# A change to a kernel

A Trainium2 kernel in Tile. Each change is traced through the code before it is run; then its result is given, and at the end why.

## The inputs

From the reference program:

~~~python
kernel_name = 'mk_adj_resnorm_d1_adj_256_054488'
def setup_inputs(seed: int = 0):
    np.random.seed(seed)
    _w = jnp.asarray
    def _rec_inputs():
        import jax
        import jax.numpy as jnp
        _gk = jax.random.key(seed)
        x = -7.109e-05 + 0.9999 * jax.random.normal(jax.random.fold_in(_gk, 1), (8, 2048, 256), jnp.float32)
        _a = jax.random.bernoulli(jax.random.fold_in(_gk, 2), 0.00390625, (2048, 2048))
        _a = jnp.logical_or(_a, jnp.swapaxes(_a, -1, -2))
        _a = jnp.logical_or(_a, jnp.eye(2048, dtype=bool))
        adj = _a.astype(jnp.int32)
        return x, adj
    x, adj = _rec_inputs()
    def _L0_gnn_setup():
        import jax, jax.numpy as jnp
        import numpy as np
        EPS = 1e-05
        def _layernorm(x, g, b):
            mu = jnp.mean(x, axis=-1, keepdims=True)
            var = jnp.mean(jnp.square(x - mu), axis=-1, keepdims=True)
            return (x - mu) * jax.lax.rsqrt(var + EPS) * g + b
        key = jax.random.key(seed)
        ks = jax.random.split(key, 8)
        F, N, C, H = (4096, 64, 256, 8)
        x = jax.random.normal(ks[0], (F, N, C), dtype=jnp.float32)
        adj = jax.random.randint(ks[1], (N, N), 0, 2, dtype=jnp.int32)
        adj = jnp.maximum(adj, jnp.eye(N, dtype=jnp.int32))
        s = 1.0 / np.sqrt(C)
        w_qkv = jax.random.normal(ks[2], (C, 3 * C), dtype=jnp.float32) * s
        w1 = jax.random.normal(ks[3], (C, C), dtype=jnp.float32) * s
        b1 = jnp.zeros((C,), dtype=jnp.float32)
        w2 = jax.random.normal(ks[4], (C, C), dtype=jnp.float32) * s
        b2 = jnp.zeros((C,), dtype=jnp.float32)
        ln1_g = jnp.ones((C,), jnp.float32)
        ln1_b = jnp.zeros((C,), jnp.float32)
        ln2_g = jnp.ones((C,), jnp.float32)
        ln2_b = jnp.zeros((C,), jnp.float32)
        return {'x': x, 'adj': adj, 'w_qkv': w_qkv, 'ln1_g': ln1_g, 'ln1_b': ln1_b, 'ln2_g': ln2_g, 'ln2_b': ln2_b, 'w1': w1, 'b1': b1, 'w2': w2, 'b2': b2}
    _L0_gnn_all = _L0_gnn_setup()
    _L0_gnn_in = {k: v for k, v in _L0_gnn_all.items() if k in ('w_qkv', 'ln1_g', 'ln1_b', 'ln2_g', 'ln2_b', 'w1', 'b1', 'w2', 'b2', )}
    del _L0_gnn_all
    return {
        "x": x,
        "adj": adj,
        "L0_gnn_w_qkv": _L0_gnn_in["w_qkv"],
        "L0_gnn_ln1_g": _L0_gnn_in["ln1_g"],
        "L0_gnn_ln1_b": _L0_gnn_in["ln1_b"],
        "L0_gnn_ln2_g": _L0_gnn_in["ln2_g"],
        "L0_gnn_ln2_b": _L0_gnn_in["ln2_b"],
        "L0_gnn_w1": _L0_gnn_in["w1"],
        "L0_gnn_b1": _L0_gnn_in["b1"],
        "L0_gnn_w2": _L0_gnn_in["w2"],
        "L0_gnn_b2": _L0_gnn_in["b2"],
    }
~~~

## The kernel

This version passes the check below. Parts that the changes do not touch are left out, as marked.

~~~python
import math
from collections import deque
from contextlib import ExitStack
import concourse.bass as bass
import concourse.tile as tile
from concourse import mybir
from concourse._compat import with_exitstack
from concourse.masks import make_identity
F32 = mybir.dt.float32
BF16 = mybir.dt.bfloat16
I32 = mybir.dt.int32
I8 = mybir.dt.int8
F8 = mybir.dt.float8e5
AF = mybir.ActivationFunctionType
ALU = mybir.AluOpType
AX = mybir.AxisListType
P = 128
H = 8
D = 32
CH = 512
EPS = 1e-5
SUM_MIN = 1e-25
SUM_MAX = 1e19
BANK, MORE, WAIT, TURNED, ROOM, INPUTS = -1, -2, -3, -4, -5, -10
STEP, UNIT, TURN, KEPT = 2200, 1024, 1400, 2200
MASKED = -57344.0
CODE = -5.0
BIG = 2.0 ** 64
LOWEST = -3.0e38
def stats(nc, small, t, mhalf):
    st = small.tile([P, nc.vector.BN_STATS_DIM], F32, name="st")
    nc.vector.bn_stats(st, t)
    mv = small.tile([P, nc.vector.BN_AGGR_DIM], F32, name="mv")
    nc.vector.bn_aggr(mv, st)
    rs = small.tile([P, 1], F32, name="rs")
    nc.gpsimd.tensor_scalar(rs, mv[:, 1:2], EPS, 1.0, op0=ALU.add, op1=ALU.mult)
    nc.gpsimd.tensor_tensor(rs, rs, mhalf, ALU.pow)
    return mv, rs
def in_columns(nc, out, lhsT, rhs, start, stop):
    for r in range(0, P, D):
        nc.tensor.matmul(out[r:r + D], lhsT[:, r:r + D], rhs, start=start, stop=stop)
def normalize(nc, dst, t, mv, rs):
    nc.vector.tensor_scalar(dst, t, mv[:, 0:1], rs, op0=ALU.subtract, op1=ALU.mult)
@with_exitstack
def fast_path(ctx, tc, cst, x, adj, out, RS):
    nc = tc.nc
    F, N, C = x.shape
    NCK, TPC, MB = N // CH, CH // P, N // P
    LD = 3
    dp = ctx.enter_context(tc.tile_pool(name="dp", bufs=1, space=bass.MemoryType.DRAM))
    mkp = ctx.enter_context(tc.tile_pool(name="mkp", bufs=MB // 2 + 1))
    ld = ctx.enter_context(tc.tile_pool(name="ld", bufs=LD))
    kp = ctx.enter_context(tc.tile_pool(name="kp", bufs=3 * NCK - 1))
    qp = ctx.enter_context(tc.tile_pool(name="qp", bufs=4))
    vp = ctx.enter_context(tc.tile_pool(name="vp", bufs=3 * NCK - 1))
    pp = ctx.enter_context(tc.tile_pool(name="pp", bufs=12))
    work = ctx.enter_context(tc.tile_pool(name="work", bufs=1))
    yp = ctx.enter_context(tc.tile_pool(name="yp", bufs=2))
    op = ctx.enter_context(tc.tile_pool(name="op", bufs=1))
    small = ctx.enter_context(tc.tile_pool(name="small", bufs=4))
    ps_s = [ctx.enter_context(tc.tile_pool(name=f"ps_s{i}", bufs=1, space=bass.MemoryType.PSUM)) for i in range(3)]
    ps_x = [ctx.enter_context(tc.tile_pool(name=f"ps_x{i}", bufs=1, space=bass.MemoryType.PSUM)) for i in range(2)]
    ctx.enter_context(tc.manual_schedule())
    ident, identb, wqkv, w1s, w2s = cst["ident"], cst["identb"], cst["wqkv"], cst["w1s"], cst["w2s"]
    state = {"pair": 0, "side": None, "turn": 0, "turned": False, "holder": None, "tails": 0, "credit": 0}
    def columns(out, lhsT, rhs, start, stop):
        state["credit"] -= 4 * out.shape[-1]
        in_columns(nc, out, lhsT, rhs, start, stop)
    def transposes(ps, src, ident=ident):
        state["credit"] -= TURN
        for j, s in enumerate(src):
            nc.tensor.transpose(ps[:, j * P:(j + 1) * P], s, ident)
    def score_pair():
        i = state["pair"]
        state["pair"] = (i + 1) % 3
        return ps_s[i].tile([P, 2, CH], F32, name=f"s{i}")
    def bank(dt=F32):
        shape = [P, CH] if dt == F32 else [P, 2, CH]
        if state["side"] is not None:
            i = 1 - state["side"]
            return ps_x[i].tile(shape, dt, name=f"x{i}")
        i = state["turn"]
        state["turn"] = (i + 1) % 5
        pool = ps_s[i] if i < 3 else ps_x[i - 3]
        return pool.tile(shape, dt, name=f"s{i}" if i < 3 else f"x{i - 3}")
    live = [None] * LD
    def take(shape, dt):
        live.pop(0)
        live.append(ld.tile(shape, dt, name="in"))
        return live[-1]
    def give(t):
        live[:] = [None if u is t else u for u in live]
    MD = dp.tile([NCK, MB // 2, P, 2 * CH // 4], I32, name="md")
    MK, MADE, spare = {}, {(qc, b) for qc in range(2) for b in range(MB)}, deque()
    def words(mask):
        return mask.rearrange("p b q -> p (b q)").bitcast(I32)
    def mask_piece(t, qc, k):
        MK[t, qc, k] = mkp.tile([P, 2, CH], F8, name="mask")
        return MK[t, qc, k]
    def mask_blocks(qc, mc, cv, to=None):
        for half in range(2):
            yield BANK
# ... lines 103 to 114 left out
    def mask_job(n):
        while not spare:
            yield 1
        part = spare.popleft()
        qc, b = divmod(n + 2 * MB, MB)
        col = part.bitcast(I32).rearrange("p (j m) -> p j m", j=TPC)
        nc.sync.dma_start(col, adj[qc * CH:(qc + 1) * CH, b * P:(b + 1) * P].rearrange("(j p) m -> p j m", p=P))
        yield 3
        cv = part.bitcast(BF16)[:, 0:CH]
        nc.scalar.copy(cv, part.bitcast(I32))
        yield 1
        yield BANK
        ps = bank(BF16)[:, 0, :]
        state["credit"] -= TURN // 2
        for j in range(TPC):
            nc.tensor.transpose(ps[:, j * P:(j + 1) * P], cv[:, j * P:(j + 1) * P], identb)
        m = part[:, CH // 2:3 * CH // 4].bitcast(F8)
        nc.vector.tensor_scalar(m.bitcast(I8), ps, 0.0, CODE, op0=ALU.is_le, op1=ALU.mult)
        yield 1
        nc.sync.dma_start(MD[qc, b // 2, :, b % 2 * P:(b % 2 + 1) * P], m.bitcast(I32))
        MADE.add((qc, b))
        yield 3
        if n < MB or any(part is u for u in parts[0:2]):
            spare.append(part)
    def load_mask(f, qc, k):
        nc.sync.dma_start(words(mask_piece(f, qc, k)), MD[qc, k])
    QT, KT, V, XT = {}, {}, {}, {}
    XD = [dp.tile([NCK, P, 2, CH], F32, name=f"xd{f}") for f in range(F)]
    def queries(f, c, xT):
        for g in range(2):
            yield from channels(QT, qp, "qT", (f, c, g), xT, g * P)
    def turn_rows(xc, xT):
        for a in range(2):
            yield BANK
            ps = bank()
            transposes(ps, [xc[:, j, a * P:(a + 1) * P] for j in range(TPC)])
            nc.scalar.copy(xT[:, a, :], ps)
    def turn(f, c):
        yield INPUTS - 2
        xc, xT = take([P, TPC, C], F32), take([P, 2, CH], F32)
        nc.sync.dma_start(xc, x[f, c * CH:(c + 1) * CH, :].rearrange("(j p) c -> p j c", p=P))
        yield 5
        yield from turn_rows(xc, xT)
        give(xc)
        yield 1
        nc.sync.dma_start(XD[f][c], xT)
        XT[f, c] = xT
        give(xT)
    def channels(store, pool, name, key, xT, k0):
        yield BANK
        ps = bank()
        for a in range(2):
            if a:
                yield MORE
            columns(ps, wqkv[:, a, k0:k0 + P], xT[:, a, :], start=(a == 0), stop=(a == 1))
        store[key] = pool.tile([P, CH], F32, name=name)
        nc.scalar.copy(store[key], ps)
    def reload(f, c):
        while (f, c) not in XT:
            yield 1
        yield INPUTS - 1
        xT = take([P, 2, CH], F32)
        nc.sync.dma_start(xT, XD[f][c])
        yield 5
        return xT
    def project(f, c, g, xT=None):
        if xT is None:
            xT = yield from reload(f, c)
            while len(KT) < (2 * f + g) * NCK + c:
                yield 1
        yield from channels(KT, kp, "kT", (f, c, g), xT, C + g * P)
        yield BANK
        ps = bank()
        for j in range(TPC):
            if j:
                yield MORE
            for a in range(2):
                columns(ps[:, j * P:(j + 1) * P], xT[:, a, j * P:(j + 1) * P],
                        wqkv[:, a, 2 * C + g * P:2 * C + (g + 1) * P], start=(a == 0), stop=(a == 1))
        v = vp.tile([P, TPC, P], F32, name="v")
        nc.scalar.copy(v, ps.rearrange("p (j c) -> p j c", c=P))
        V[f, c, g] = v
        give(xT)
    PT, O, OT, RC, DT = {}, {}, {}, {}, {}
    def scores(item):
        f, qc, g, mb = item
        pt = PT[item] = pp.tile([P, 4, CH], F32, name="p")
        ps2 = [score_pair() for _ in range(2)]
        for half in (1, 0):
            for j in range(2):
                r = D * (2 * half + j)
                nc.tensor.matmul(ps2[half][:, j, :], KT[f, mb // TPC, g][r:r + D, (mb % TPC) * P:(mb % TPC + 1) * P],
                                 QT[f, qc, g][r:r + D, :], start=True, stop=True)
        for half, ps in enumerate(ps2):
            nc.vector.tensor_tensor(pt[:, 2 * half:2 * half + 2, :], ps,
                                    MK[f, qc, mb // 2][:, mb % 2, None, :].to_broadcast([P, 2, CH]), ALU.add)
    def exponentials(item):
        nc.scalar.activation(PT[item], PT[item], AF.Exp, scale=1.0 / math.sqrt(D))
    LAST = MB - 1
    def values(item):
        f, qc, g, mb = item
        grp = (f, qc, g)
        if mb == 0:
            i = state["side"]
            O[grp] = ps_x[i].tile([P, CH], F32, name=f"x{i}")
        for h in range(4):
            r = D * h
            nc.tensor.matmul(O[grp][r:r + D, :], V[f, mb // TPC, g][:, mb % TPC, r:r + D], PT[item][:, h, :],
                             start=(mb == 0), stop=(mb == LAST))
        if mb == LAST:
            OT[grp] = op.tile([P, CH], F32, name=f"oT{g}")
            nc.scalar.copy(OT[grp], O.pop(grp))
    POOLED = (0, 3, 6, 8, 10, 12, 14)
    MOVED = ((1, 4, 7, 11), (2, 5, 9, 13))
    ALONE = 15
    ENDED = MB - 5
    SUM = 4
    def add_up(item):
        f, qc, g, mb = item
        for chain in MOVED:
            if mb in chain[1:] and not ((f, qc, g) == items[-1][:3] and mb >= ENDED):
                nc.gpsimd.dma_start(PT[f, qc, g, chain[0]], PT.pop(item), accum_op=ALU.add)
        if mb in POOLED[1:] and not ((f, qc, g) == items[-1][:3] and mb >= ENDED):
            first = PT[f, qc, g, POOLED[0]]
            nc.gpsimd.tensor_tensor(first, first, PT.pop(item), ALU.add)
    def norm(t, per=1):
        mv = small.tile([P, TPC, nc.vector.BN_AGGR_DIM], F32, name="mv")
        for j in range(TPC):
            st = small.tile([P, nc.vector.BN_STATS_DIM], F32, name="st")
            nc.vector.bn_stats(st, t[:, j, :])
            nc.vector.bn_aggr(mv[:, j, :], st)
            if j % per == per - 1:
                yield 1
        rs = small.tile([P, TPC], F32, name="rs")
        nc.gpsimd.tensor_scalar(rs, mv[:, :, 1], EPS, 1.0, op0=ALU.add, op1=ALU.mult)
        nc.gpsimd.tensor_tensor(rs, rs, cst["mhalf"], ALU.pow)
        nb = small.tile([P, TPC], F32, name="nb")
        nc.gpsimd.tensor_tensor(nb, mv[:, :, 0], rs, ALU.mult)
        nc.gpsimd.tensor_scalar(nb, nb, -1.0, 1.0, op0=ALU.mult, op1=ALU.mult)
        yield 2
        for j in range(TPC):
            nc.scalar.activation(t[:, j, :], t[:, j, :], AF.Identity, bias=nb[:, j:j + 1], scale=rs[:, j:j + 1])
            if j % per == per - 1:
                yield 1
    def rows(v):
        return v[:, None, :].to_broadcast([P, TPC, C])
    def denominator(f, qc, g, ready):
        grp = (f, qc, g)
        blocks = [ALONE, MOVED[0][0], POOLED[0], MOVED[1][0]]
        late = {2: ready - 1, 3: ready}
        if (f, qc, g) == items[-1][:3]:
            blocks = [POOLED[0], 11, 12, MOVED[0][0], 13, 14, MOVED[1][0], 15]
            late = {n: len(items) - k for n, k in ((2, 2), (3, 1), (4, 1), (5, 0), (6, 0), (7, 0))}
        yield BANK
        ps = bank()
        for n, block in enumerate(blocks):
            if n:
                yield MORE
            while state["now"] < late.get(n, 0):
                yield WAIT
            term = PT.pop((f, qc, g, block))
            state["credit"] -= 4 * CH
            for h in range(4):
                r = D * h
                nc.tensor.matmul(ps[r:r + D, :], cst["halves"][:, g, :], term[:, h, :], start=(n == 0), stop=(n == len(blocks) - 1))
        if g == 0:
            DT[f, qc] = op.tile([P, CH], F32, name="dT")
            nc.scalar.copy(DT[f, qc], ps)
            return
        dT = DT.pop((f, qc))
        nc.vector.tensor_tensor(dT, ps, dT, ALU.add)
        yield 1
        yield BANK
        ps = bank()
        transposes(ps, [dT[:, j::TPC] for j in range(TPC)])
        rc = RC[f, qc] = op.tile([P, TPC, H], F32, name="rc")
        den = ps.rearrange("p (j c) -> p j c", c=P)[:, :, ::D // 2]
        nc.vector.reciprocal(rc, den)
        nc.vector.tensor_tensor(RS[:, 0], RS[:, 0], den, ALU.add)
        nc.vector.tensor_tensor(RS[:, 1], RS[:, 1], den, ALU.min)
        begin = items.index((f, qc, g, LAST)) + SUM + 2
        start(begin, outcome(f, qc) if (f, qc) != (F - 1, NCK - 1) else finish(f, qc), begin)
    def outcome(f, qc):
        yield ROOM
        state["tails"] += 1
        xin = x[f, qc * CH:(qc + 1) * CH, :].rearrange("(p j) c -> p j c", p=P)
        y = yp.tile([P, TPC, C], F32, name="y")
        yield from divide(f, qc, y)
        nc.gpsimd.dma_start(y, xin, accum_op=ALU.add)
        begin = items.index((f, qc, 1, LAST)) + SUM + 2
        if (f, qc) == (F - 1, NCK - 2):
            xb = take([P, TPC, C], F32)
            nc.sync.dma_start(xb, xin)
            start(begin + 8, tail(f, qc, y, xin, 2, xb), begin + 11)
        else:
            start(begin + 10, tail(f, qc, y, xin), begin + 26)
    def divide(f, qc, y):
        rc = RC.pop((f, qc))
        for gg in range(2):
            oT = OT.pop((f, qc, gg))
            yield BANK
            ps = bank()
            transposes(ps, [oT[:, j::TPC] for j in range(TPC)])
            nc.vector.tensor_tensor(y[:, :, gg * P:(gg + 1) * P].rearrange("p j (h d) -> p j h d", d=D),
                                    ps.rearrange("p (j h d) -> p j h d", h=4, d=D),
                                    rc[:, :, gg::2, None].to_broadcast([P, TPC, 4, D]), ALU.mult)
    def tail(f, qc, y, xin, per=1, xb=None):
        yield from norm(y, per)
        yield from feed_forward(y)
        if xb is not None:
            nc.gpsimd.tensor_tensor(xb, xb, rows(cst["be2r"]), ALU.add)
        yield 1
        z = y
        yield from norm(z, per)
        nc.gpsimd.tensor_tensor(z, z, rows(cst["g2r"]), ALU.mult)
        yield 1
        nc.gpsimd.tensor_tensor(z, z, rows(cst["be2r"]) if xb is None else xb, ALU.add)
        yield 1
        if xb is None:
            nc.gpsimd.dma_start(z, xin, accum_op=ALU.add)
            yield 7
        yield from norm(z, per)
        nc.sync.dma_start(out[f, qc * CH:(qc + 1) * CH, :].rearrange("(p j) c -> p j c", p=P), z)
        state["tails"] -= 1
    def half_stats(t):
        mv = small.tile([P, 2, nc.vector.BN_AGGR_DIM], F32, name="mv")
        for j in range(2):
            st = small.tile([P, nc.vector.BN_STATS_DIM], F32, name="st")
            nc.vector.bn_stats(st, t[:, j, :])
            nc.vector.bn_aggr(mv[:, j, :], st)
        rs = small.tile([P, 2], F32, name="rs")
        nc.gpsimd.tensor_scalar(rs, mv[:, :, 1], EPS, 1.0, op0=ALU.add, op1=ALU.mult)
        nc.gpsimd.tensor_tensor(rs, rs, cst["mhalf"][:, 0:2], ALU.pow)
        return mv, rs
    def half_norm(t, mv, rs):
        nb = small.tile([P, 2], F32, name="nb")
        nc.vector.scalar_tensor_tensor(nb, mv[:, :, 0], -1.0, rs, op0=ALU.mult, op1=ALU.mult)
        for j in range(2):
            nc.scalar.activation(t[:, j, :], t[:, j, :], AF.Identity, bias=nb[:, j:j + 1], scale=rs[:, j:j + 1])
    def half_rows(h, y, xr, xb, yT, hT, dst):
        own = slice(2 * h, 2 * h + 2)
        q = slice(2 * h * P, 2 * (h + 1) * P)
        y, xr, xb = y[:, own], xr[:, own], xb[:, own]
        def row2(v):
            return v[:, None, :].to_broadcast([P, 2, C])
        nc.vector.tensor_tensor(y, y, xr, ALU.add)
        if h:
            yield
        found = half_stats(y)
        yield
        half_norm(y, *found)
        nc.gpsimd.tensor_tensor(xr, y, row2(cst["g1r"]), ALU.mult)
        nc.gpsimd.tensor_tensor(xr, xr, row2(cst["be1b2r"]), ALU.add)
        yield
        ps = bank()
        transposes(ps, [y[:, j, a * P:(a + 1) * P] for a in range(2) for j in range(2)])
        for a in range(2):
            nc.scalar.activation(yT[:, a, q], ps[:, a * 2 * P:(a + 1) * 2 * P], AF.Identity,
                                 bias=cst["be1c"][:, a:a + 1], scale=cst["g1c"][:, a:a + 1])
        yield
        ps = bank()
        for d in range(2):
            for a in range(2):
                columns(ps[:, d * 2 * P:(d + 1) * 2 * P], w1s[:, a, d * P:(d + 1) * P], yT[:, a, q], start=(a == 0), stop=(a == 1))
            nc.scalar.activation(hT[:, d, q], ps[:, d * 2 * P:(d + 1) * 2 * P], AF.Relu, bias=cst["b1s"][:, d:d + 1], scale=1.0)
        yield
        ps = bank()
        for j in range(2):
            for d in range(2):
                columns(ps[:, j * C:(j + 1) * C], hT[:, d, (2 * h + j) * P:(2 * h + j + 1) * P], w2s[:, d, :],
                        start=(d == 0), stop=(d == 1))
        z = y
        nc.vector.tensor_tensor(z, ps.rearrange("p (b c) -> p b c", c=C), xr, ALU.add)
        found = half_stats(z)
        yield
        half_norm(z, *found)
        yield
        nc.vector.tensor_tensor(z, z, row2(cst["g2r"]), ALU.mult)
        nc.vector.tensor_tensor(z, z, xb, ALU.add)
        found = half_stats(z)
        yield
        half_norm(z, *found)
        nc.sync.dma_start(dst[:, own], z)
    def finish(f, qc):
        y = yp.tile([P, TPC, C], F32, name="y")
        xr, xb = state["rows"]
        yield from divide(f, qc, y)
        yT, hT = (work.tile([P, 2, CH], F32, name=n) for n in ("turned", "hT"))
        dst = out[f, qc * CH:(qc + 1) * CH, :].rearrange("(p j) c -> p j c", p=P)
        both = [half_rows(h, y, xr, xb, yT, hT, dst) for h in range(2)]
        while both:
            for e in list(both):
                if next(e, both) is both:
                    both.remove(e)
            yield 1
    def feed_forward(y):
        yield TURNED
        state["turned"] = True
        yT = work.tile([P, 2, CH], F32, name="turned")
        for a in range(2):
            yield BANK
            ps = bank()
            transposes(ps, [y[:, j, a * P:(a + 1) * P] for j in range(TPC)])
            nc.scalar.activation(yT[:, a, :], ps, AF.Identity, bias=cst["be1c"][:, a:a + 1], scale=cst["g1c"][:, a:a + 1])
        yield 1
        nc.gpsimd.tensor_tensor(y, y, rows(cst["g1r"]), ALU.mult)
        yield 1
        nc.gpsimd.tensor_tensor(y, y, rows(cst["be1b2r"]), ALU.add)
        hT = work.tile([P, 2, CH], F32, name="hT")
        for d in range(2):
            yield BANK
            ps = bank()
            for a in range(2):
                if a:
                    yield MORE
                columns(ps, w1s[:, a, d * P:(d + 1) * P], yT[:, a, :], start=(a == 0), stop=(a == 1))
            nc.scalar.activation(hT[:, d, :], ps, AF.Relu, bias=cst["b1s"][:, d:d + 1], scale=1.0)
        state["turned"] = False
        yield 1
        z = y
        for jj in range(0, TPC, 2):
            yield BANK
            ps = bank()
            for j in range(jj, jj + 2):
                if j > jj:
                    yield MORE
                for d in range(2):
                    columns(ps[:, (j - jj) * C:(j - jj + 1) * C], hT[:, d, j * P:(j + 1) * P], w2s[:, d, :],
                            start=(d == 0), stop=(d == 1))
            nc.vector.tensor_tensor(z[:, jj:jj + 2, :], ps.rearrange("p (b c) -> p b c", c=C), z[:, jj:jj + 2, :], ALU.add)
    fill = []
    def start(t, gen, due):
        fill.append([t, gen, 1, due])
        fill.sort(key=lambda e: e[3])
    def resume(e, t):
        e[2] = next(e[1], None)
        state["holder"] = e if e[2] in (MORE, WAIT) else None if state["holder"] is e else state["holder"]
        if e[2] is None:
            fill.remove(e)
        elif e[2] > 0:
            e[0] = t + e[2]
    def advance(t, finish=False):
        state["credit"] = min(max(state["credit"], 0) + STEP, KEPT)
        state["now"] = t
        free = not state["holder"]
        def more():
            if state["holder"] and state["holder"][2] == WAIT:
                return False
            due = [e[3] for e in fill if e[2] == BANK and e[0] <= t or e is state["holder"]]
            return finish or state["credit"] >= UNIT or min(due) <= t
        if state["holder"]:
            resume(state["holder"], t)
            while state["holder"] and more():
                resume(state["holder"], t)
        inputs = True
        for e in list(fill):
            while e[2] is not None and e[0] <= t and e is not state["holder"]:
                if e[2] == BANK:
                    if not free or not more():
                        break
                    free = False
                elif e[2] < INPUTS:
                    inputs = inputs and not any(u is not None for u in live[:INPUTS - e[2]])
                    if not inputs:
                        break
                elif e[2] == TURNED and state["turned"] or e[2] == ROOM and state["tails"] == 2:
                    break
                resume(e, t)
            while e is state["holder"] and more():
                resume(e, t)
    items = [(f, qc, g, mb) for f in range(F) for qc in range(NCK) for g in range(2) for mb in range(MB)]
    LEAD = 2
    FRAME = 2 * NCK * MB
    def ask(f, c):
        xT = yield from reload(f, c)
        yield from queries(f, c, xT)
        give(xT)
    NEXT = {1: [(turn, 0)], 2: [(ask, 1)], 20: [(turn, 1)], 34: [(ask, 2)], 40: [(project, 0, 0)], 50: [(turn, 2)],
            60: [(project, 1, 0)], 66: [(ask, 3)], 72: [(turn, 3)], 80: [(project, 2, 0)], 98: [(ask, 0)], 100: [(project, 3, 0)],
            104: [(project, 0, 1)], 108: [(project, 1, 1)], 112: [(project, 2, 1)], 116: [(project, 3, 1)]}
    LATER = {80: [], 100: [(project, 2, 0)], 104: [(project, 3, 0)], 108: [(project, 0, 1)], 112: [(project, 1, 1)],
             116: [(project, 2, 1)], 120: [(project, 3, 1)]}
    def begin():
        todo = deque((qc, c) for qc in range(2) for c in range(NCK))
        rows, cols = [], deque()
        def fetch():
            if todo:
                qc, c = todo.popleft()
                t = pp.tile([P, 4, CH], F32, name="p").bitcast(I32)
                nc.sync.dma_start(t, adj[qc * CH:(qc + 1) * CH, c * CH:(c + 1) * CH].rearrange("(j p) m -> p j m", p=P))
                cols.append((qc, c, t))
        for c in range(NCK):
            rows.append(pp.tile([P, 4, CH], F32, name="p"))
# ... lines 508 to 511 left out
        while cols:
            qc, c, col = cols.popleft()
            if c % 2 == 0:
                two = pp.tile([P, 4, CH], F32, name="p").rearrange("p a q -> p (a q)").bitcast(BF16)
# ... lines 516 to 528 left out
            elif qc == 1:
                yield from project(0, c, 1, xT)
            if qc and c % 2 == 0:
                out4 = take([P, 4, 2, CH], F8)
                give(out4)
            yield from mask_blocks(qc, c, cv, [out4[:, c % 2 * 2 + i] for i in range(2)] if qc else None)
            if (qc, c) == (1, NCK - 1):
                for k in range(LEAD):
                    scores(items[k])
                exponentials(items[0])
    for _ in begin():
        pass
    state["side"] = 0
    n_mask = 0
    both = yp.tile([P, TPC, C], F32, name="y").rearrange("p j c -> p (j c)")
    parts = [kp.tile([P, CH], F32, name="kT"), vp.tile([P, TPC, P], F32, name="v").rearrange("p j c -> p (j c)"),
             both[:, 0:CH], both[:, CH:2 * CH]]
    spare.extend(parts)
    for t, (f, qc, g, mb) in enumerate(items):
        if g == 1 and mb % 2 and (f + 1 < F or qc + 1 < NCK):
            t0 = t
            while not {((qc + 1) % NCK, b) for b in (mb - 1, mb)} <= MADE:
                advance(t0, finish=True)
                t0 += 1
            load_mask(f + (qc + 1) // NCK, (qc + 1) % NCK, mb // 2)
        while n_mask < 2 * MB and t >= 2 + 9 * n_mask // 4:
            start(t, mask_job(n_mask), 3 * MB - 2 + n_mask if n_mask < MB else 4 * MB - 2 + n_mask)
            n_mask += 1
        for what, *which in (NEXT if f else {**NEXT, **LATER}).get(t % FRAME, []):
            to = f if what is ask and which[0] else f + 1
            if to < F:
                at = (0, 0, 0) if what is turn else (which[0], 0, 0) if what is ask else (0, which[1], which[0] * TPC)
                start(t, what(to, *which), t + 3 * MB if what is turn else items.index((to, *at)) - LEAD - 1)
        if t == len(items) - MB // 2:
            xr, xb = state["rows"] = [take([P, TPC, C], F32) for _ in range(2)]
            nc.sync.dma_start(xr, x[f, qc * CH:(qc + 1) * CH, :].rearrange("(p j) c -> p j c", p=P))
        if t == len(items) - 2:
            nc.gpsimd.tensor_tensor(xb, xr, rows(cst["be2r"]), ALU.add)
        if t:
            advance(t)
        if t + 1 < len(items):
            exponentials(items[t + 1])
        if t + LEAD < len(items):
            nf, _, ng, nmb = items[t + LEAD]
            t0 = t
            while (nf, nmb // TPC, ng) not in V:
                advance(t0, finish=True)
                t0 += 1
            scores(items[t + LEAD])
        values(items[t])
        add_up(items[t])
        if mb == LAST and t + 1 < len(items):
            start(t + 2, denominator(f, qc, g, t + SUM), t + SUM + 4)
        if t == len(items) - 3:
            start(t, denominator(f, qc, g, t), t)
    t = len(items)
    state["side"] = None
    while fill:
        t += 1
        advance(t, finish=True)
@with_exitstack
def general_path(ctx, tc, cst, x, adj, out):
    nc = tc.nc
    F, N, C = x.shape
    NT, NCK, TPC = N // P, N // CH, CH // P
    keep = ctx.enter_context(tc.tile_pool(name="gkeep", bufs=1))
    wk = ctx.enter_context(tc.tile_pool(name="gwork", bufs=1))
    small = ctx.enter_context(tc.tile_pool(name="gsmall", bufs=2))
    psp = ctx.enter_context(tc.tile_pool(name="gps", bufs=2, space=bass.MemoryType.PSUM))
    ident = cst["ident"]
    wqkv, w1s, w2s = cst["wqkv"], cst["w1s"], cst["w2s"]
    qsel = keep.tile([P, 2], F32, name="qsel")
    for i in range(4):
        for par in range(2):
            nc.gpsimd.memset(qsel[i * D:(i + 1) * D, par:par + 1], 1.0 / math.sqrt(D) / BIG if i % 2 == par else 0.0)
    KT = keep.tile([P, 2, N], F32, name="gk")
    QT = keep.tile([P, 2, N], F32, name="gq")
    V = keep.tile([P, NT, C], F32, name="gv")
    with tc.For_i(0, F, 1) as f:
        for c in range(NCK):
            xc = wk.tile([P, TPC, C], F32, name="gx")
            nc.sync.dma_start(xc, x[bass.ds(f, 1), c * CH:(c + 1) * CH, :].rearrange("o (j p) c -> p (o j) c", p=P))
            xT = wk.tile([P, 2, CH], F32, name="gxT")
            ps = psp.tile([P, 2, CH], F32, name="g")
            for a in range(2):
                for j in range(TPC):
                    nc.tensor.transpose(ps[:, a, j * P:(j + 1) * P], xc[:, j, a * P:(a + 1) * P], ident)
            nc.scalar.copy(xT, ps)
            for dst, k0 in ((KT, C), (QT, 0)):
                ps = psp.tile([P, 2, CH], F32, name="g")
# ... lines 619 to 623 left out
            ps = psp.tile([P, 2, CH], F32, name="g")
# ... lines 625 to 630 left out
        with tc.For_i(0, N, P) as n0:
            xs = wk.tile([P, C], F32, name="gxs")
            nc.sync.dma_start(xs, x[bass.ds(f, 1), bass.ds(n0, P), :].rearrange("o p c -> p (o c)"))
            ai = wk.tile([P, N], I32, name="gai")
            nc.sync.dma_start(ai, adj[bass.ds(n0, P), :])
            adjs = wk.tile([P, N], F32, name="gadj")
            nc.vector.tensor_scalar(adjs, ai, 0.0, -1.0, op0=ALU.is_le, op1=ALU.mult)
            q = wk.tile([P, 2, P], F32, name="gqn")
            nc.vector.tensor_copy(q, QT[:, :, bass.ds(n0, P)])
            qz = wk.tile([P, 2, 2, P], F32, name="gqz")
            for par in range(2):
                nc.vector.tensor_scalar(qz[:, :, par, :], q, qsel[:, par:par + 1], None, op0=ALU.mult)
            y = wk.tile([P, C], F32, name="gy")
            for h in range(H):
                g, i = divmod(h, 4)
                j, par = divmod(i, 2)
                sm = wk.tile([P, N], F32, name="gsm")
                mx = small.tile([P, NCK], F32, name="gmx")
                for mc in range(NCK):
                    ps = psp.tile([P, CH], F32, name="g")
# ... lines 651 to 655 left out
                nb = small.tile([P, 1], F32, name="gnb")
                nc.vector.tensor_reduce(nb, mx, AX.X, ALU.max, negate=True)
                sums = small.tile([P, 1], F32, name="gsum")
                nc.scalar.activation(sm, sm, AF.Exp, bias=nb, scale=1.0, accum_out=sums)
                rsum = small.tile([P, 1], F32, name="grs")
                nc.vector.reciprocal(rsum, sums)
                o = psp.tile([P, D], F32, name="go")
                for mc in range(NCK):
                    pt = psp.tile([P, TPC, P], F32, name="g")
                    for r in range(TPC):
                        nc.tensor.transpose(pt[:, r, :], sm[:, mc * CH + r * P:mc * CH + (r + 1) * P], ident)
                    pts = wk.tile([P, TPC, P], F32, name="gpt")
# ... lines 668 to 677 left out
            py = psp.tile([P, 2, P], F32, name="g")
            for a in range(2):
                nc.tensor.transpose(py[:, a, :], y[:, a * P:(a + 1) * P], ident)
            yT = wk.tile([P, 2, P], F32, name="gyT")
            nc.scalar.copy(yT, py)
            ph = psp.tile([P, 2, P], F32, name="g")
# ... lines 684 to 686 left out
            hT = wk.tile([P, 2, P], F32, name="ghT")
            for d in range(2):
                nc.scalar.activation(hT[:, d, :], ph[:, d, :], AF.Relu, bias=cst["b1s"][:, d:d + 1], scale=1.0)
            pf = psp.tile([P, C], F32, name="g")
            for d in range(2):
                nc.tensor.matmul(pf, hT[:, d, :], w2s[:, d, :], start=(d == 0), stop=(d == 1))
            z = wk.tile([P, C], F32, name="gz")
# ... lines 694 to 719 left out
):
    nc = tc.nc
    F, N, C = x.shape
    assert C == H * D == 2 * P and N % CH == 0
    NCK, TPC = N // CH, CH // P
    const = ctx.enter_context(tc.tile_pool(name="const", bufs=1))
    cst = {}
    def weight(name, src):
        t = cst[name] = const.tile([P, 2, src.shape[1]], F32, name=name)
        nc.scalar.dma_start(t, src.rearrange("(a p) k -> p a k", p=P))
    def row_of(pool, name, v):
        t = cst[name] = pool.tile([P, C], F32, name=name)
        nc.gpsimd.dma_start(t, bass.AP(tensor=v.tensor, offset=v.offset, ap=[[0, P], [1, C]]))
    def cols_of(name, v):
        t = cst[name] = const.tile([P, 2], F32, name=name)
        nc.gpsimd.dma_start(t, v.rearrange("(a p) -> p a", p=P))
# ... lines 736 to 743 left out
    with tc.tile_pool(name="tmp", bufs=1) as tmp:
        row_of(tmp, "b2r", b2)
        nc.gpsimd.tensor_tensor(cst["be1b2r"], cst["be1b2r"], cst.pop("b2r"), ALU.add)
    cst["ident"] = const.tile([P, P], F32, name="ident")
    make_identity(nc, cst["ident"])
    cst["identb"] = const.tile([P, P], BF16, name="identb")
    nc.vector.tensor_copy(cst["identb"], cst["ident"])
    cst["ones"] = const.tile([P, D], F32, name="ones")
    nc.gpsimd.memset(cst["ones"], 1.0)
    cst["mhalf"] = const.tile([P, TPC], F32, name="mhalf")
    nc.gpsimd.memset(cst["mhalf"], -0.5)
    cst["halves"] = const.tile([P, 2, D], F32, name="halves")
# ... lines 756 to 758 left out
    RS = const.tile([P, 2, TPC, H], F32, name="RS")
# ... lines 760 to 762 left out
    with tc.tile_pool(name="gd", bufs=1) as gd, \
            tc.tile_pool(name="gdp", bufs=1, space=bass.MemoryType.PSUM) as gdp:
        ok = gd.tile([P, 2], F32, name="ok")
# ... lines 766 to 769 left out
        ps = gdp.tile([2, 1], F32, name="okp")
        nc.tensor.matmul(ps, ok, cst["ones"][:, 0:1], start=True, stop=True)
        n_ok = gd.tile([2, 1], F32, name="nok")
        nc.vector.tensor_copy(n_ok, ps)
        ps1 = gdp.tile([1, 1], F32, name="okq")
        nc.tensor.matmul(ps1, n_ok, cst["ones"][0:2, 0:1], start=True, stop=True)
        bad = gd.tile([1, 1], I32, name="bad")
        nc.vector.tensor_scalar(bad, ps1, 2.0 * P, None, op0=ALU.is_lt)
        flag = nc.values_load(bad[0:1, 0:1], min_val=0, max_val=1)
    with tc.If(flag > 0):
        with tc.tile_pool(name="grow", bufs=1) as grow:
# ... lines 781 to 783 left out
_PRE = "L0_gnn_"
_INS = ["x", "adj"] + [_PRE + n for n in ("w_qkv", "ln1_g", "ln1_b", "ln2_g", "ln2_b", "w1", "b1", "w2", "b2")]
_OUTS = [((8, 2048, 256), "float32")]
def kernel(**inputs):
# ... lines 788 to 794 left out
    for name in _INS:
        a = _np.ascontiguousarray(inputs[name])
        arrays[f"in_{name}_dram"] = a
        args.append(nc.dram_tensor(f"in_{name}_dram", a.shape, _mybir.dt.from_np(a.dtype), kind="ExternalInput").ap())
    for i, (shape, dtype) in enumerate(_OUTS):
        dt = _mybir.dt.from_np(_np.dtype(dtype))
        args.append(nc.dram_tensor(f"out_{i}_dram", shape, dt, kind="ExternalOutput").ap())
# ... lines 802 to 806 left out
~~~

## The check

Each version is built for the chip and then run in the instruction-level simulator with its race detector on. The run must end, and the outputs must be finite and agree with the reference within bounds. A version can fail by a data race, a semaphore race, a deadlock, NaN or inf, wrong values, a read of memory that it has not written, or a refusal by the build. The simulator fills memory that was never written with NaN and refuses most reads of bytes that still belong to an earlier tile. Tile gives a tile its slot at its first write; tiles of one tag take their slots in the order in which the code first writes them, while other ready work may be reordered; a deadlock over slots is found when the kernel is built. The race detector takes semaphore waits and drains, with what follows from them, as order. Queue order serves between TensorE's matmuls and transposes, except in the row-tile case below; on another engine it does not order a compute instruction's write after an earlier compute instruction's read, whatever the distance. It also counts as data races, when nothing orders them, two engines on one PSUM bank and 32-partition quadrant, reads included; two matmuls from different row tiles of one tiling mode into one bank and quadrant; and two Pool instructions in which different Q7 cores both read or both write the same 16 partitions, the cores being counted from each operand's start partition. A wait on an engine's compute instruction covers its earlier compute instructions. Most reads of SBUF or PSUM bytes last written under another tensor's name are refused, padding included.

## Change 1, to the kernel above

~~~diff
--- before.py
+++ after.py
@@ -195,11 +195,29 @@
         nc.scalar.copy(v, ps.rearrange("p (j c) -> p j c", c=P))
         V[f, c, g] = v
         give(xT)
+    ENDING = (F - 1, NCK - 1, 1)
+    HQ = CH // 2
+    def parted(pt):
+        return pt.rearrange("p a (b q) -> p (a b) q", b=2).rearrange("p (b i) q -> p b i q", b=2)
     PT, O, OT, RC, DT = {}, {}, {}, {}, {}
     def scores(item):
         f, qc, g, mb = item
         pt = PT[item] = pp.tile([P, 4, CH], F32, name="p")
         ps2 = [score_pair() for _ in range(2)]
+        if item[:3] == ENDING:
+            h, k = divmod(mb, MB // 2)
+            views = [ps.rearrange("p a (b q) -> p (a b) q", b=2) for ps in ps2]
+            for first in (0, 1):
+                for b in (1, 0):
+                    for a in range(2):
+                        i = 2 * a + (first + b) % 2
+                        r, m = D * i, 2 * k + b
+                        nc.tensor.matmul(views[b][:, i, :], KT[f, m // TPC, g][r:r + D, (m % TPC) * P:(m % TPC + 1) * P],
+                                         QT[f, qc, g][r:r + D, h * HQ:(h + 1) * HQ], start=True, stop=True)
+            for b in range(2):
+                nc.vector.tensor_tensor(parted(pt)[:, b], views[b],
+                                        MK[f, qc, k][:, b, None, h * HQ:(h + 1) * HQ].to_broadcast([P, 4, HQ]), ALU.add)
+            return
         for half in (1, 0):
             for j in range(2):
                 r = D * (2 * half + j)
@@ -214,6 +232,21 @@
     def values(item):
         f, qc, g, mb = item
         grp = (f, qc, g)
+        if grp == ENDING:
+            h, k = divmod(mb, MB // 2)
+            if k == 0:
+                O[grp] = ps_x[state["side"]].tile([P, CH], F32, name=f"x{state['side']}")
+            for b in range(2):
+                m = 2 * k + b
+                for i in range(4):
+                    r = D * i
+                    nc.tensor.matmul(O[grp][r:r + D, 0:HQ], V[f, m // TPC, g][:, m % TPC, r:r + D], parted(PT[item])[:, b, i, :],
+                                     start=(m == 0), stop=(m == LAST))
+            if k == MB // 2 - 1:
+                if h == 0:
+                    OT[grp] = op.tile([P, CH], F32, name=f"oT{g}")
+                nc.scalar.copy(OT[grp][:, h * HQ:(h + 1) * HQ], O.pop(grp)[:, 0:HQ])
+            return
         if mb == 0:
             i = state["side"]
             O[grp] = ps_x[i].tile([P, CH], F32, name=f"x{i}")
@@ -227,16 +260,24 @@
     POOLED = (0, 3, 6, 8, 10, 12, 14)
     MOVED = ((1, 4, 7, 11), (2, 5, 9, 13))
     ALONE = 15
-    ENDED = MB - 5
     SUM = 4
     def add_up(item):
         f, qc, g, mb = item
+        if item[:3] == ENDING:
+            h = mb // (MB // 2) * (MB // 2)
+            if mb - h in (2, 4):
+                first = PT[f, qc, g, h]
+                nc.gpsimd.tensor_tensor(first, first, PT.pop(item), ALU.add)
+            elif mb - h == 3:
+                nc.gpsimd.dma_start(PT[f, qc, g, h + 1], PT.pop(item), accum_op=ALU.add)
+            return
         for chain in MOVED:
-            if mb in chain[1:] and not ((f, qc, g) == items[-1][:3] and mb >= ENDED):
+            if mb in chain[1:]:
                 nc.gpsimd.dma_start(PT[f, qc, g, chain[0]], PT.pop(item), accum_op=ALU.add)
-        if mb in POOLED[1:] and not ((f, qc, g) == items[-1][:3] and mb >= ENDED):
+        if mb in POOLED[1:]:
             first = PT[f, qc, g, POOLED[0]]
             nc.gpsimd.tensor_tensor(first, first, PT.pop(item), ALU.add)
+    CALM = (15, 0, 1)
     def norm(t, per=1):
         mv = small.tile([P, TPC, nc.vector.BN_AGGR_DIM], F32, name="mv")
         for j in range(TPC):
@@ -262,9 +303,6 @@
         grp = (f, qc, g)
         blocks = [ALONE, MOVED[0][0], POOLED[0], MOVED[1][0]]
         late = {2: ready - 1, 3: ready}
-        if (f, qc, g) == items[-1][:3]:
-            blocks = [POOLED[0], 11, 12, MOVED[0][0], 13, 14, MOVED[1][0], 15]
-            late = {n: len(items) - k for n, k in ((2, 2), (3, 1), (4, 1), (5, 0), (6, 0), (7, 0))}
         yield BANK
         ps = bank()
         for n, block in enumerate(blocks):
@@ -293,19 +331,25 @@
         nc.vector.tensor_tensor(RS[:, 0], RS[:, 0], den, ALU.add)
         nc.vector.tensor_tensor(RS[:, 1], RS[:, 1], den, ALU.min)
         begin = items.index((f, qc, g, LAST)) + SUM + 2
-        start(begin, outcome(f, qc) if (f, qc) != (F - 1, NCK - 1) else finish(f, qc), begin)
+        start(begin, outcome(f, qc), begin)
     def outcome(f, qc):
         yield ROOM
         state["tails"] += 1
         xin = x[f, qc * CH:(qc + 1) * CH, :].rearrange("(p j) c -> p j c", p=P)
         y = yp.tile([P, TPC, C], F32, name="y")
-        yield from divide(f, qc, y)
-        nc.gpsimd.dma_start(y, xin, accum_op=ALU.add)
         begin = items.index((f, qc, 1, LAST)) + SUM + 2
         if (f, qc) == (F - 1, NCK - 2):
             xb = take([P, TPC, C], F32)
             nc.sync.dma_start(xb, xin)
-            start(begin + 8, tail(f, qc, y, xin, 2, xb), begin + 11)
+            yield from divide(f, qc, y)
+            yield 1
+            nc.vector.tensor_tensor(y, y, xb, ALU.add)
+            start(begin + 3, tail(f, qc, y, xin, 2, xb), begin + 18)
+            return
+        yield from divide(f, qc, y)
+        nc.gpsimd.dma_start(y, xin, accum_op=ALU.add)
+        if f == F - 1:
+            start(begin + 7, tail(f, qc, y, xin, 2), begin + 18)
         else:
             start(begin + 10, tail(f, qc, y, xin), begin + 26)
     def divide(f, qc, y):
@@ -325,7 +369,9 @@
             nc.gpsimd.tensor_tensor(xb, xb, rows(cst["be2r"]), ALU.add)
         yield 1
         z = y
-        yield from norm(z, per)
+        yield from norm(z, per if per == 1 else TPC)
+        while xb is None and f == F - 1 and state["now"] % MB not in CALM:
+            yield 1
         nc.gpsimd.tensor_tensor(z, z, rows(cst["g2r"]), ALU.mult)
         yield 1
         nc.gpsimd.tensor_tensor(z, z, rows(cst["be2r"]) if xb is None else xb, ALU.add)
@@ -351,62 +397,99 @@
         nc.vector.scalar_tensor_tensor(nb, mv[:, :, 0], -1.0, rs, op0=ALU.mult, op1=ALU.mult)
         for j in range(2):
             nc.scalar.activation(t[:, j, :], t[:, j, :], AF.Identity, bias=nb[:, j:j + 1], scale=rs[:, j:j + 1])
-    def half_rows(h, y, xr, xb, yT, hT, dst):
-        own = slice(2 * h, 2 * h + 2)
-        q = slice(2 * h * P, 2 * (h + 1) * P)
-        y, xr, xb = y[:, own], xr[:, own], xb[:, own]
+    def closing(h):
+        f, qc, g = ENDING
+        own, part, t0 = slice(2 * h, 2 * h + 2), slice(h * HQ, (h + 1) * HQ), len(items) - MB // 2 * (2 - h)
+        terms = [(5, 6), (1, 7), (0, 7), (6, 8), (7, 8)]
+        dst = out[f, qc * CH + h * HQ:qc * CH + (h + 1) * HQ, :].rearrange("(p j) c -> p j c", p=P)
         def row2(v):
             return v[:, None, :].to_broadcast([P, 2, C])
+        yield BANK
+        ps = bank()
+        for n, (block, when) in enumerate(terms):
+            if n:
+                yield MORE
+            while state["now"] < t0 + when:
+                yield WAIT
+            term = parted(PT.pop((*ENDING, block + h * MB // 2)))
+            state["credit"] -= 4 * CH
+            for b in range(2):
+                for i in range(4):
+                    r = D * i
+                    nc.tensor.matmul(ps[r:r + D, 0:HQ], cst["halves"][:, g, :], term[:, b, i, :],
+                                     start=(n + b == 0), stop=(n + b == len(terms)))
+        dT = DT[f, qc]
+        nc.vector.tensor_tensor(dT[:, part], ps[:, 0:HQ], dT[:, part], ALU.add)
+        if h == 0:
+            state["y"] = yp.tile([P, TPC, C], F32, name="y")
+            state["ff"] = [work.tile([P, 2, CH], F32, name=n) for n in ("turned", "hT")]
+        y, (yT, hT) = state["y"][:, own], state["ff"]
+        xr, xb = (t[:, own] for t in state["rows"])
+        def turned_sums():
+            ps = bank()
+            transposes(ps, [dT[:, part][:, j::2] for j in range(2)])
+            den = ps[:, 0:HQ].rearrange("p (j c) -> p j c", c=P)[:, :, ::D // 2]
+            rc = op.tile([P, 2, H], F32, name="rc")
+            nc.vector.reciprocal(rc, den)
+            return rc, den
+        def count(den):
+            nc.vector.tensor_tensor(RS[:, 0, own], RS[:, 0, own], den, ALU.add)
+            nc.vector.tensor_tensor(RS[:, 1, own], RS[:, 1, own], den, ALU.min)
+        yield 1
+        if h == 0:
+            yield BANK
+            rc, den = turned_sums()
+            count(den)
+        yield BANK
+        po = bank()
+        transposes(po, [OT[f, qc, gg][:, part][:, j::2] for gg in range(2) for j in range(2)])
+        if h:
+            rc, den = turned_sums()
+        for gg in range(2):
+            nc.vector.tensor_tensor(y[:, :, gg * P:(gg + 1) * P].rearrange("p j (h d) -> p j h d", d=D),
+                                    po[:, gg * HQ:(gg + 1) * HQ].rearrange("p (j h d) -> p j h d", h=4, d=D),
+                                    rc[:, :, gg::2, None].to_broadcast([P, 2, 4, D]), ALU.mult)
         nc.vector.tensor_tensor(y, y, xr, ALU.add)
+        found = half_stats(y)
         if h:
-            yield
-        found = half_stats(y)
-        yield
+            count(den)
+        yield 1
         half_norm(y, *found)
         nc.gpsimd.tensor_tensor(xr, y, row2(cst["g1r"]), ALU.mult)
         nc.gpsimd.tensor_tensor(xr, xr, row2(cst["be1b2r"]), ALU.add)
-        yield
+        yield BANK
         ps = bank()
         transposes(ps, [y[:, j, a * P:(a + 1) * P] for a in range(2) for j in range(2)])
         for a in range(2):
-            nc.scalar.activation(yT[:, a, q], ps[:, a * 2 * P:(a + 1) * 2 * P], AF.Identity,
+            nc.scalar.activation(yT[:, a, part], ps[:, a * HQ:(a + 1) * HQ], AF.Identity,
                                  bias=cst["be1c"][:, a:a + 1], scale=cst["g1c"][:, a:a + 1])
-        yield
-        ps = bank()
+        yield 1
         for d in range(2):
+            yield BANK
+            ps = bank()
             for a in range(2):
-                columns(ps[:, d * 2 * P:(d + 1) * 2 * P], w1s[:, a, d * P:(d + 1) * P], yT[:, a, q], start=(a == 0), stop=(a == 1))
-            nc.scalar.activation(hT[:, d, q], ps[:, d * 2 * P:(d + 1) * 2 * P], AF.Relu, bias=cst["b1s"][:, d:d + 1], scale=1.0)
-        yield
+                columns(ps[:, 0:HQ], w1s[:, a, d * P:(d + 1) * P], yT[:, a, part], start=(a == 0), stop=(a == 1))
+            nc.scalar.activation(hT[:, d, part], ps[:, 0:HQ], AF.Relu, bias=cst["b1s"][:, d:d + 1], scale=1.0)
+        yield 1
+        yield BANK
         ps = bank()
         for j in range(2):
+            if j:
+                yield MORE
             for d in range(2):
-                columns(ps[:, j * C:(j + 1) * C], hT[:, d, (2 * h + j) * P:(2 * h + j + 1) * P], w2s[:, d, :],
-                        start=(d == 0), stop=(d == 1))
+                columns(ps[:, j * C:(j + 1) * C], hT[:, d, part][:, j * P:(j + 1) * P], w2s[:, d, :], start=(d == 0), stop=(d == 1))
         z = y
         nc.vector.tensor_tensor(z, ps.rearrange("p (b c) -> p b c", c=C), xr, ALU.add)
         found = half_stats(z)
-        yield
+        yield 1
         half_norm(z, *found)
-        yield
+        yield 1
         nc.vector.tensor_tensor(z, z, row2(cst["g2r"]), ALU.mult)
         nc.vector.tensor_tensor(z, z, xb, ALU.add)
         found = half_stats(z)
-        yield
+        yield 1
         half_norm(z, *found)
-        nc.sync.dma_start(dst[:, own], z)
-    def finish(f, qc):
-        y = yp.tile([P, TPC, C], F32, name="y")
-        xr, xb = state["rows"]
-        yield from divide(f, qc, y)
-        yT, hT = (work.tile([P, 2, CH], F32, name=n) for n in ("turned", "hT"))
-        dst = out[f, qc * CH:(qc + 1) * CH, :].rearrange("(p j) c -> p j c", p=P)
-        both = [half_rows(h, y, xr, xb, yT, hT, dst) for h in range(2)]
-        while both:
-            for e in list(both):
-                if next(e, both) is both:
-                    both.remove(e)
-            yield 1
+        nc.sync.dma_start(dst, z)
     def feed_forward(y):
         yield TURNED
         state["turned"] = True
@@ -559,10 +642,11 @@
             if to < F:
                 at = (0, 0, 0) if what is turn else (which[0], 0, 0) if what is ask else (0, which[1], which[0] * TPC)
                 start(t, what(to, *which), t + 3 * MB if what is turn else items.index((to, *at)) - LEAD - 1)
-        if t == len(items) - MB // 2:
+        if t == len(items) - MB:
             xr, xb = state["rows"] = [take([P, TPC, C], F32) for _ in range(2)]
-            nc.sync.dma_start(xr, x[f, qc * CH:(qc + 1) * CH, :].rearrange("(p j) c -> p j c", p=P))
-        if t == len(items) - 2:
+            nc.sync.dma_start(xr.rearrange("p (h j) c -> p h j c", h=2),
+                              x[f, qc * CH:(qc + 1) * CH, :].rearrange("(h p j) c -> p h j c", h=2, p=P))
+        if t == len(items) - MB + 6:
             nc.gpsimd.tensor_tensor(xb, xr, rows(cst["be2r"]), ALU.add)
         if t:
             advance(t)
@@ -579,8 +663,9 @@
         add_up(items[t])
         if mb == LAST and t + 1 < len(items):
             start(t + 2, denominator(f, qc, g, t + SUM), t + SUM + 4)
-        if t == len(items) - 3:
-            start(t, denominator(f, qc, g, t), t)
+        for h in range(2):
+            if t == len(items) - MB // 2 * (2 - h) + 4:
+                start(t + 1, closing(h), len(items) + h)
     t = len(items)
     state["side"] = None
     while fill:
~~~

### Trace

1. Hunks in order.
 - `ENDING`, `HQ`, `parted`: names and a [P,2,4,256] view of a `p` tile.
 - `scores`: for group (7,3,1), eight K=32 matmuls into two `ps_s` pair tiles, then two DVE mask adds.
 - `values`: half-width O in `ps_x[0]`, two passes of 8 items, two copies into `oT1`.
 - `add_up`, `CALM`, `denominator`: last-group special cases go; items 2 and 4 are added to 0, item 3 to 1 by DMA, per half.
 - `outcome`, `tail`: new start times, DVE add of `xb`, calm wait for f=7.
 - `closing(h)` replaces `half_rows` and `finish`: tags y, turned, hT, rc, and banks.
 - Main loop: `rows` taken at len-16, `xb` at len-10, `closing` started at T=5 and T=13 (T = item number within ENDING).

2. Shapes in `scores`. `ps.rearrange("p a (b q) -> p (a b) q", b=2)` turns [P,2,512] into [P,4,256]; slice i starts at i*1024 bytes, so i=0,1 lie in the first 2 KiB bank and i=2,3 in the second. `parted(pt)[:, b]` is [P,4,256] and the mask broadcasts to the same shape. With h,k = divmod(mb,8), item 0 covers blocks 0,1 for queries 0..255, item 7 blocks 14,15, item 8 blocks 0,1 for queries 256..511, item 15 blocks 14,15. `MK[f,qc,k][:, b]` matches m=2k+b. The values are right, and no later mask load reuses a slot.

3. Issue order of the eight matmuls, with `i = 2 * a + (first + b) % 2` and row tile r=32i. first=0: b=1 gives i=1, 3; b=0 gives i=0, 2. first=1: b=1 gives i=0, 2; b=0 gives i=1, 3. Bank 0 of `views[1]` therefore receives matmul 1 from row tile 32 and matmul 5 from row tile 0. Both have K=32 and 128 output partitions, so all four quadrants are shared. The columns differ (256..511 against 0..255), but the Trainium skill's PSUM page says two TensorE writes from different row tiles of one tiling mode into one bank and quadrant collide, disjoint columns not excepted in the rule. The other three banks have the same pattern.

4. Is there a wait between matmuls 1 and 5? The waits at the tile's first writes are on DVE's reading of the previous `s` tile. Matmuls 5 to 8 read the same KT and QT and write tiles already opened, and no new wait appears. The only other order is the TensorE queue, and the check excludes it across row tiles. The replaced code put `ps2[half][:, j, :]` in one bank per row tile, so the question did not arise there.

5. Does the interleaving supply order? Matmul 3 uses row tile 0 before matmul 5, and the Trainium skill's TensorE page reports matmuls ending in program order. Matmul 5 would follow 3, and 3 would end after 1. That is an argument from timing; no semaphore or drain carries it, and the check accepts only those. On the check's terms the pair is unordered. The finding stands, with doubt only about whether the detector credits such a chain.

6. `values`. All matmuls have K=128 and M=32, one row tile with column tiles. start at m=0 and stop at m=15 occur once per half; columns 0:256 alone are written and copied. The h=1 tile reuses `ps_x[0]` after the ScalarE copy. Sound.

7. `p` slots, 12 in all. Credit is `min(max(c,0)+2200, 2200)`, thus 2200 each step, and one bank job can start per step. At T=7 live tiles are 0,1,5,6,7,8,9, seven; the earlier group's four heads are gone. That group's denominator takes all four at T=1..4, one per step; at T=8 `scores` leaves 0,1,5..10. `closing(0)` then pops one term per step from T=10. The count never passes 12.

8. Terms in `closing`. Items 2, 4 (into 0) and 3 (into 1) are popped by `add_up`; 0,1,5,6,7 are popped by `terms`, each after its `values`. `start=(n + b == 0)` is true once and `stop` at n=4,b=1 only. Sums cover all eight items. `DT[f, qc]` is written by the g=0 denominator, which sorts earlier (due T=7 against len). Complete.

9. `y` has two slots. Could the closing `y` be written before tail(7,1) is emitted? Relative to X1, that group's last item, the tail starts at 13, feed-forward waits for the denominator of 18..21, runs about 22..28, and the second norm ends about 33. 33+15=48, modulo 16 is 0, which `CALM` admits. It continues at 33, 34, 35, 42 and ends near 48. The closing `y` is first written after X1+57. No cycle.

10. turned and hT have one slot each, and `closing` does not test `TURNED`. Tail(7,2) first runs at T=-7; its hT work is at T=5..7 and its last hT read at T=9. `closing(0)` writes `yT` after T=13. Ordered in emission.

11. Two banks at once: `po = bank()` followed by `turned_sums()` for h=1. That needs now past len, since term (7, 8) waits for t0+8=len; by then `state["side"] = None` and the rotation gives different pools. For h=0 `rc` is finished with ps before `po` is taken. No self-wait.

12. Rows. The DMA pattern `(h p j)` places row 256h+2p+j at partition p; `[:, part][:, j::2]` brings the same query to p; `dst` uses `(p j)` within the half. `xb` is made at len-10, before `xr` is overwritten. `take` at len-16 leaves the xb of outcome(7,2) in the third slot. RS[:, 0, own] is [P,2,8], the shape of `den`. Values agree.

13. Weighing. Space, slots, values and initialization close. The one fault is step 3: two row tiles per PSUM bank in `scores`, ordered by nothing but the queue, in each of the 16 items of ENDING. It would be met there, at the first such item. The forecast is a data race, tempered by the deliberate spacing in step 5.

Verdict before the run: it fails with a data race (chance of passing: 30 in 100).

### Result

The version failed with a data race.

~~~text
PsumBankConflict: PSUM bank conflict (core 0): PE WRITE(s1_26782) and the earlier PE WRITE(s1_26782) both use PSUM bank 2, partitions 0-31, and nothing orders them: the earlier instruction is PE instruction #14941 and engine PE is only synchronized with PE instructions through #14936. PSUM collision: two Tensor Engine matmuls from different row tiles (stationary operands at SBUF partitions 32 and 0, tiling mode 32x128) write the same PSUM bank quadrant (partitions 0-127 and 0-127) without ordering. The PE array runs different row tiles of one tiling mode concurrently; on trn2 this is NRT error 1004 (PSUM_COLLISION) at 4 or more fp32 columns per matmul and silently wrong sums at 1-2 columns.
Prior Instruction I-26783 :  PE Matmult wait:S[DVE_49]>=3047 out=[dt.float32@s1_26782_set+256:[[1024, 128], [1, 256]]] in=[dt.float32@qT_25998_set+16384:[[512, 32], [1, 256]], dt.float32@kT_23983_set+16512:[[512, 32], [1, 128]]] start_tensor_calc=True stop_tensor_calc=True tile_size=(32, 128) tile_position=(32, 0) 
Current Instruction I-26787 :  PE Matmult out=[dt.float32@s1_26782_set:[[1024, 128], [1, 256]]] in=[dt.float32@qT_25998_set:[[512, 32], [1, 256]], dt.float32@kT_23983_set+128:[[512, 32], [1, 128]]] start_tensor_calc=True stop_tensor_calc=True tile_size=(32, 128) tile_position=(0, 0) 
~~~

## Trying a fix

Step 3 found it: PE #14941 writes columns 0..255 of `s1_26782` in PSUM bank 2 from row tile 0, and I-26783 wrote columns 256..511 from row tile 32, both over partitions 0-127. PE is synchronized only through #14936. Each bank needs a single row tile; one head per bank supplies that.

~~~diff
--- before.py
+++ after.py
@@ -207,15 +207,15 @@
         if item[:3] == ENDING:
             h, k = divmod(mb, MB // 2)
-            views = [ps.rearrange("p a (b q) -> p (a b) q", b=2) for ps in ps2]
-            for first in (0, 1):
-                for b in (1, 0):
-                    for a in range(2):
-                        i = 2 * a + (first + b) % 2
-                        r, m = D * i, 2 * k + b
-                        nc.tensor.matmul(views[b][:, i, :], KT[f, m // TPC, g][r:r + D, (m % TPC) * P:(m % TPC + 1) * P],
+            for b in range(2):
+                for half in (1, 0):
+                    for j in range(2):
+                        r, m = D * (2 * half + j), 2 * k + b
+                        nc.tensor.matmul(ps2[half][:, j, b * HQ:(b + 1) * HQ],
+                                         KT[f, m // TPC, g][r:r + D, (m % TPC) * P:(m % TPC + 1) * P],
                                          QT[f, qc, g][r:r + D, h * HQ:(h + 1) * HQ], start=True, stop=True)
-            for b in range(2):
-                nc.vector.tensor_tensor(parted(pt)[:, b], views[b],
-                                        MK[f, qc, k][:, b, None, h * HQ:(h + 1) * HQ].to_broadcast([P, 4, HQ]), ALU.add)
+            for half, ps in enumerate(ps2):
+                nc.vector.tensor_tensor(parted(pt)[:, :, 2 * half:2 * half + 2, :],
+                                        ps.rearrange("p a (b q) -> p b a q", b=2),
+                                        MK[f, qc, k][:, :, None, h * HQ:(h + 1) * HQ].to_broadcast([P, 2, 2, HQ]), ALU.add)
             return
         for half in (1, 0):
~~~

Head i now has a bank of its own, holding both key blocks, so every bank sees one row tile and queue order suffices. The mask add reads the pair as [P,2,2,256] and leaves `parted` as its readers expect it. Tile counts and the two DVE adds per item stay. Risks are the permuted four-dimensional view and a second fault in `closing` or the tail timing, which the stop at the first ENDING item may have hidden. Chance of passing: 77 in 100.

The patched version passed the check.

The pass confirms that one head per bank cures the fault, with the change kept; it was not run on a chip. No wait is added, and the passing run also went through `closing`, which the failing run stopped before. The try says that "PE #14941 writes columns 0..255"; #14941 is I-26783, on 256..511, and I-26787 writes 0..255. "Each bank needs a single row tile" is too strong: a wait between the tiles would also serve. No other printed place needs mending.

## Why change 1 failed

The Trainium skill's PSUM page gives the deciding rule: different row tiles may not access one bank at the same time, and software must order them. Before the change, `ps2[half][:, j, :]` gave each row tile its own bank.

The hazard is real on trn2. Whether this spacing collides is not run: matmul 3, on row tile 0, lies between, and the skill's TensorE page reports matmuls ending in program order.

The trace in hindsight. Steps 3 and 4 decided it and hold. The result settles step 5's doubt: the detector gives no credit to the chain through matmul 3 on row tile 0. Steps 7, 9 and 10 rest partly on estimated scheduler times (`closing(0)` popping from T=10, feed-forward at 22..28, hT work at T=5..7), which the printed message does not show. The patched version leaves that schedule alone, so its pass supports their conclusions, not those exact times. No second fault showed.

To carry over. When a change moves row-tiled matmul outputs within PSUM, list the row tile that writes each bank and quadrant. Two different row tiles of one tiling mode there need a wait or an explicit drain, and neither disjoint columns nor matmuls placed between them count as order for the checker.
